# Trimming Vector-engine self-waits in the edge-group routine of the experts phase, with the step counts of its loops adjusted

A Trainium2 kernel in raw Bass, reviewed for correctness before it was run.

## The reference

~~~python
import numpy as np
import jax
import jax.numpy as jnp
def _softmax(x, axis=-1):
    return jax.nn.softmax(x, axis=axis)
def _gelu(x):
    return jax.nn.gelu(x, approximate=True)
def _silu(x):
    return jax.nn.silu(x)
def _sigmoid(x):
    return jax.nn.sigmoid(x)
def _layernorm(x, axis=-1, eps=1e-05):
    m = jnp.mean(x, axis=axis, keepdims=True)
    v = jnp.var(x, axis=axis, keepdims=True)
    return (x - m) / jnp.sqrt(v + eps)
def _scatter_add(tgt, idx, src, axis=0):
    return tgt.at[idx].add(src)
def _segment_sum(src, seg, n):
    return jax.ops.segment_sum(src, seg, n)
kernel_name = 'mk_gps_d1_gnn_r32_f3b2b7'
def setup_inputs(seed: int=0):
    np.random.seed(seed)
    _w = jnp.asarray
    def _rec_inputs():
        import jax
        import jax.numpy as jnp
        _gk = jax.random.key(seed)
        x = -0.0003713 + 1 * jax.random.normal(jax.random.fold_in(_gk, 1), (3125, 256), jnp.float32)
        src = jax.random.randint(jax.random.fold_in(_gk, 2), (50000,), 0, 3125, jnp.int32)
        dst = jnp.minimum((3125 * jax.random.uniform(jax.random.fold_in(_gk, 3), (50000,)) ** 2.0).astype(jnp.int32), 99999)
        _o = jnp.argsort(dst, stable=True)
        src = src[_o]
        dst = dst[_o]
        edge_attr_64 = -9.77346e-05 + 0.999888 * jax.random.normal(jax.random.fold_in(_gk, 12), (50000, 64), jnp.float32)
        return (x, src, dst, edge_attr_64)
    x, src, dst, edge_attr_64 = _rec_inputs()
    def _L0_gnn_setup():
        import jax, jax.numpy as jnp
        import numpy as np
        N_NODES = 50000
        N_EDGES = 25000
        IN_DIM = 256
        E_DIM = 64
        N_HEADS = 8
        OUT_DIM = 32
        NEG_SLOPE = 0.2
        key = jax.random.key(seed)
        ks = jax.random.split(key, 10)
        return {'feat': jax.random.normal(ks[0], (N_NODES, IN_DIM), dtype=jnp.float32), 'edge_attr': jax.random.normal(ks[1], (N_EDGES, E_DIM), dtype=jnp.float32), 'src': jax.random.randint(ks[2], (N_EDGES,), 0, N_NODES, dtype=jnp.int32), 'dst': jax.random.randint(ks[3], (N_EDGES,), 0, N_NODES, dtype=jnp.int32), 'W_fc': jax.random.normal(ks[4], (IN_DIM, N_HEADS * OUT_DIM), dtype=jnp.float32) * (1.0 / np.sqrt(IN_DIM)), 'W_e': jax.random.normal(ks[5], (E_DIM, N_HEADS * OUT_DIM), dtype=jnp.float32) * (1.0 / np.sqrt(E_DIM)), 'attn_h': jax.random.normal(ks[6], (N_HEADS, OUT_DIM), dtype=jnp.float32) * 0.1, 'attn_e': jax.random.normal(ks[7], (N_HEADS, OUT_DIM), dtype=jnp.float32) * 0.1, 'attn_t': jax.random.normal(ks[8], (N_HEADS, OUT_DIM), dtype=jnp.float32) * 0.1, 'bias': jnp.zeros((N_HEADS, OUT_DIM), dtype=jnp.float32)}
    _L0_gnn_all = _L0_gnn_setup()
    _L0_gnn_in = {k: v for k, v in _L0_gnn_all.items() if k in ('W_fc', 'W_e', 'attn_h', 'attn_e', 'attn_t', 'bias')}
    del _L0_gnn_all
    def _L0_mix_setup():
        import jax, jax.numpy as jnp
        import numpy as np
        A, Bc, Cc = (0.5, 1.0, 1.0)
        H = 8
        EPS = 1e-12
        def _normalize(t):
            n = jnp.linalg.norm(t, axis=-1, keepdims=True)
            return t / jnp.maximum(n, EPS)
        key = jax.random.key(seed)
        ks = jax.random.split(key, 5)
        B, N, C = (8, 64, 256)
        D = C // H
        x = jax.random.normal(ks[0], (B, N, C), dtype=jnp.float32)
        Wqkv = jax.random.normal(ks[1], (3 * H * D, C), dtype=jnp.float32) * 0.02
        bqkv = jnp.zeros((3 * H * D,), dtype=jnp.float32)
        Wproj = jax.random.normal(ks[2], (C, H * D), dtype=jnp.float32) * 0.02
        bproj = jnp.zeros((C,), dtype=jnp.float32)
        temperature = jnp.ones((1, H, 1, 1), dtype=jnp.float32)
        return {'x': x, 'Wqkv': Wqkv, 'bqkv': bqkv, 'Wproj': Wproj, 'bproj': bproj, 'temperature': temperature}
    _L0_mix_all = _L0_mix_setup()
    _L0_mix_in = {k: v for k, v in _L0_mix_all.items() if k in ('Wqkv', 'bqkv', 'Wproj', 'bproj', 'temperature')}
    del _L0_mix_all
    def _L0_ffn_setup():
        import jax, jax.numpy as jnp
        import numpy as np
        B, N, D = (16, 128, 256)
        NUM_EXPERTS, TOP_K, HEADS = (4, 2, 4)
        N_EDGES = 32768
        LN_EPS = 1e-05
        def _layernorm(x, g, b):
            mu = x.mean(-1, keepdims=True)
            var = ((x - mu) ** 2).mean(-1, keepdims=True)
            return (x - mu) * jax.lax.rsqrt(var + LN_EPS) * g + b
        def _forward(x, edge_index, W_gat, att_src, att_dst, b_gat, ln_gamma, ln_beta, W1, b1, W2, b2):
            Bc, Nc, Dc = x.shape
            M = Bc * Nc
            x_flat = x.reshape(M, Dc)
            h = (x_flat @ W_gat).reshape(M, HEADS, NUM_EXPERTS)
            loops = jnp.arange(M, dtype=edge_index.dtype)
            src = jnp.concatenate([edge_index[0], loops])
            dst = jnp.concatenate([edge_index[1], loops])
            a_src = (h * att_src).sum(-1)
            a_dst = (h * att_dst).sum(-1)
            e = jax.nn.leaky_relu(a_src[src] + a_dst[dst], negative_slope=0.2)
            e_max = jax.ops.segment_max(e, dst, num_segments=M)
            ee = jnp.exp(e - e_max[dst])
            denom = jax.ops.segment_sum(ee, dst, num_segments=M)
            alpha = ee / (denom[dst] + 1e-16)
            msg = h[src] * alpha[:, :, None]
            agg = jax.ops.segment_sum(msg, dst, num_segments=M).reshape(M, HEADS * NUM_EXPERTS) + b_gat
            scores = _layernorm(agg, ln_gamma, ln_beta).reshape(M, HEADS, NUM_EXPERTS).mean(1)
            scores = scores.reshape(Bc, Nc, NUM_EXPERTS)
            topk_s, topk_i = jax.lax.top_k(scores, TOP_K)
            w = jax.nn.softmax(topk_s, axis=-1)
            out = jnp.zeros_like(x)
            for ei in range(NUM_EXPERTS):
                g = jnp.where(topk_i == ei, w, 0.0).sum(-1)
                hh = jax.nn.gelu(x @ W1[ei] + b1[ei], approximate=False)
                out = out + g[..., None] * (hh @ W2[ei] + b2[ei])
            return out
        key = jax.random.key(seed)
        ks = jax.random.split(key, 8)
        s = 0.05
        return {'x': jax.random.normal(ks[0], (B, N, D), jnp.float32), 'W_gat': jax.random.normal(ks[1], (D, HEADS * NUM_EXPERTS), jnp.float32) * s, 'att_src': jax.random.normal(ks[2], (HEADS, NUM_EXPERTS), jnp.float32) * s, 'att_dst': jax.random.normal(ks[3], (HEADS, NUM_EXPERTS), jnp.float32) * s, 'b_gat': jnp.zeros((HEADS * NUM_EXPERTS,), jnp.float32), 'ln_gamma': jnp.ones((HEADS * NUM_EXPERTS,), jnp.float32), 'ln_beta': jnp.zeros((HEADS * NUM_EXPERTS,), jnp.float32), 'W1': jax.random.normal(ks[4], (NUM_EXPERTS, D, 2 * D), jnp.float32) * s, 'b1': jnp.zeros((NUM_EXPERTS, 2 * D), jnp.float32), 'W2': jax.random.normal(ks[5], (NUM_EXPERTS, 2 * D, D), jnp.float32) * s, 'b2': jnp.zeros((NUM_EXPERTS, D), jnp.float32), 'edge_index': jax.random.randint(ks[6], (2, N_EDGES), 0, B * N, jnp.int32)}
    _L0_ffn_all = _L0_ffn_setup()
    _L0_ffn_in = {k: v for k, v in _L0_ffn_all.items() if k in ('W_gat', 'att_src', 'att_dst', 'b_gat', 'ln_gamma', 'ln_beta', 'W1', 'b1', 'W2', 'b2', 'edge_index')}
    del _L0_ffn_all
    return {'x': x, 'src': src, 'dst': dst, 'edge_attr_64': edge_attr_64, 'L0_gnn_W_fc': _L0_gnn_in['W_fc'], 'L0_gnn_W_e': _L0_gnn_in['W_e'], 'L0_gnn_attn_h': _L0_gnn_in['attn_h'], 'L0_gnn_attn_e': _L0_gnn_in['attn_e'], 'L0_gnn_attn_t': _L0_gnn_in['attn_t'], 'L0_gnn_bias': _L0_gnn_in['bias'], 'L0_mix_Wqkv': _L0_mix_in['Wqkv'], 'L0_mix_bqkv': _L0_mix_in['bqkv'], 'L0_mix_Wproj': _L0_mix_in['Wproj'], 'L0_mix_bproj': _L0_mix_in['bproj'], 'L0_mix_temperature': _L0_mix_in['temperature'], 'L0_ffn_W_gat': _L0_ffn_in['W_gat'], 'L0_ffn_att_src': _L0_ffn_in['att_src'], 'L0_ffn_att_dst': _L0_ffn_in['att_dst'], 'L0_ffn_b_gat': _L0_ffn_in['b_gat'], 'L0_ffn_ln_gamma': _L0_ffn_in['ln_gamma'], 'L0_ffn_ln_beta': _L0_ffn_in['ln_beta'], 'L0_ffn_W1': _L0_ffn_in['W1'], 'L0_ffn_b1': _L0_ffn_in['b1'], 'L0_ffn_W2': _L0_ffn_in['W2'], 'L0_ffn_b2': _L0_ffn_in['b2'], 'L0_ffn_edge_index': _L0_ffn_in['edge_index']}
def reference(x, src, dst, edge_attr_64, L0_gnn_W_fc, L0_gnn_W_e, L0_gnn_attn_h, L0_gnn_attn_e, L0_gnn_attn_t, L0_gnn_bias, L0_mix_Wqkv, L0_mix_bqkv, L0_mix_Wproj, L0_mix_bproj, L0_mix_temperature, L0_ffn_W_gat, L0_ffn_att_src, L0_ffn_att_dst, L0_ffn_b_gat, L0_ffn_ln_gamma, L0_ffn_ln_beta, L0_ffn_W1, L0_ffn_b1, L0_ffn_W2, L0_ffn_b2, L0_ffn_edge_index):
    import jax
    import jax.numpy as jnp
    def _L0_gnn_ref(feat, edge_attr, src, dst, W_fc, W_e, attn_h, attn_e, attn_t, bias):
        import jax, jax.numpy as jnp
        import numpy as np
        N_NODES = 50000
        N_EDGES = 25000
        IN_DIM = 256
        E_DIM = 64
        N_HEADS = 8
        OUT_DIM = 32
        NEG_SLOPE = 0.2
        N = feat.shape[0]
        H, D = attn_h.shape
        ft = (feat @ W_fc).reshape(N, H, D)
        eh = jnp.einsum('nhd,hd->nh', ft, attn_h)
        et = jnp.einsum('nhd,hd->nh', ft, attn_t)
        fe = (edge_attr @ W_e).reshape(-1, H, D)
        ee = jnp.einsum('ehd,hd->eh', fe, attn_e)
        e = jax.nn.leaky_relu(eh[src] + ee + et[dst], negative_slope=NEG_SLOPE)
        e_max = jax.ops.segment_max(e, dst, num_segments=N)
        e_max = jax.lax.stop_gradient(jnp.where(jnp.isfinite(e_max), e_max, 0.0))
        ex = jnp.exp(e - e_max[dst])
        denom = jax.ops.segment_sum(ex, dst, num_segments=N)
        a = ex / denom[dst]
        msg = ft[src] * a[:, :, None]
        rst = jax.ops.segment_sum(msg, dst, num_segments=N)
        rst = rst + bias[None, :, :]
        return rst.reshape(N, H * D)
    def _L0_mix_ref(x, Wqkv, bqkv, Wproj, bproj, temperature):
        import jax, jax.numpy as jnp
        import numpy as np
        A, Bc, Cc = (0.5, 1.0, 1.0)
        H = 8
        EPS = 1e-12
        def _normalize(t):
            n = jnp.linalg.norm(t, axis=-1, keepdims=True)
            return t / jnp.maximum(n, EPS)
        B, N, C = x.shape
        D = C // H
        scale = float(D) ** 0.25
        qkv = (x @ Wqkv.T + bqkv).reshape(B, N, 3, H, D)
        qkv = jnp.transpose(qkv, (2, 0, 3, 1, 4))
        q, k, v = (qkv[0], qkv[1], qkv[2])
        q = q * scale
        v1 = jnp.concatenate([jnp.ones((B, H, N, 1), dtype=v.dtype), v], axis=-1)
        qn = _normalize(q) * (scale * temperature)
        kn = _normalize(k) * scale
        vN = v1 / N
        kv_mod = jnp.einsum('bhni,bhnj,bhne->bhije', kn, kn, vN)
        kv = jnp.einsum('bhnd,bhne->bhde', kn, vN)
        vsum = jnp.sum(vN, axis=-2)[:, :, None, :]
        y = A * jnp.einsum('bhni,bhnj,bhije->bhne', qn, qn, kv_mod) + scale ** 2 * Bc * jnp.einsum('bhnd,bhde->bhne', qn, kv) + scale ** 4 * Cc * vsum
        y_norm, y = (y[..., :1], y[..., 1:])
        y = y / y_norm
        out = jnp.transpose(y, (0, 2, 1, 3)).reshape(B, N, H * D)
        return out @ Wproj.T + bproj
    def _L0_ffn_ref(x, W_gat, att_src, att_dst, b_gat, ln_gamma, ln_beta, W1, b1, W2, b2, edge_index):
        import jax, jax.numpy as jnp
        import numpy as np
        B, N, D = (16, 128, 256)
        NUM_EXPERTS, TOP_K, HEADS = (4, 2, 4)
        N_EDGES = 32768
        LN_EPS = 1e-05
        def _layernorm(x, g, b):
            mu = x.mean(-1, keepdims=True)
            var = ((x - mu) ** 2).mean(-1, keepdims=True)
            return (x - mu) * jax.lax.rsqrt(var + LN_EPS) * g + b
        def _forward(x, edge_index, W_gat, att_src, att_dst, b_gat, ln_gamma, ln_beta, W1, b1, W2, b2):
            Bc, Nc, Dc = x.shape
            M = Bc * Nc
            x_flat = x.reshape(M, Dc)
            h = (x_flat @ W_gat).reshape(M, HEADS, NUM_EXPERTS)
            loops = jnp.arange(M, dtype=edge_index.dtype)
            src = jnp.concatenate([edge_index[0], loops])
            dst = jnp.concatenate([edge_index[1], loops])
            a_src = (h * att_src).sum(-1)
            a_dst = (h * att_dst).sum(-1)
            e = jax.nn.leaky_relu(a_src[src] + a_dst[dst], negative_slope=0.2)
            e_max = jax.ops.segment_max(e, dst, num_segments=M)
            ee = jnp.exp(e - e_max[dst])
            denom = jax.ops.segment_sum(ee, dst, num_segments=M)
            alpha = ee / (denom[dst] + 1e-16)
            msg = h[src] * alpha[:, :, None]
            agg = jax.ops.segment_sum(msg, dst, num_segments=M).reshape(M, HEADS * NUM_EXPERTS) + b_gat
            scores = _layernorm(agg, ln_gamma, ln_beta).reshape(M, HEADS, NUM_EXPERTS).mean(1)
            scores = scores.reshape(Bc, Nc, NUM_EXPERTS)
            topk_s, topk_i = jax.lax.top_k(scores, TOP_K)
            w = jax.nn.softmax(topk_s, axis=-1)
            out = jnp.zeros_like(x)
            for ei in range(NUM_EXPERTS):
                g = jnp.where(topk_i == ei, w, 0.0).sum(-1)
                hh = jax.nn.gelu(x @ W1[ei] + b1[ei], approximate=False)
                out = out + g[..., None] * (hh @ W2[ei] + b2[ei])
            return out
        return _forward(x, edge_index, W_gat, att_src, att_dst, b_gat, ln_gamma, ln_beta, W1, b1, W2, b2)
    xn = _layernorm(x, axis=-1)
    x = x + _L0_gnn_ref(xn, edge_attr_64, src, dst, L0_gnn_W_fc, L0_gnn_W_e, L0_gnn_attn_h, L0_gnn_attn_e, L0_gnn_attn_t, L0_gnn_bias) + _L0_mix_ref(xn[None], L0_mix_Wqkv, L0_mix_bqkv, L0_mix_Wproj, L0_mix_bproj, L0_mix_temperature)[0]
    x = x + _L0_ffn_ref(_layernorm(x, axis=-1)[None], L0_ffn_W_gat, L0_ffn_att_src, L0_ffn_att_dst, L0_ffn_b_gat, L0_ffn_ln_gamma, L0_ffn_ln_beta, L0_ffn_W1, L0_ffn_b1, L0_ffn_W2, L0_ffn_b2, L0_ffn_edge_index)[0]
    return x
_drawn_inputs = setup_inputs
def setup_inputs(seed=0):
    import zlib
    import numpy as np
    out = dict(_drawn_inputs(seed))
    spreads = {'L0_gnn_bias': (0.0, 0.1),
     'L0_mix_bqkv': (0.0, 0.1),
     'L0_mix_bproj': (0.0, 0.1),
     'L0_mix_temperature': (1.0, 0.6),
     'L0_ffn_b_gat': (0.0, 0.1),
     'L0_ffn_ln_gamma': (1.0, 0.2),
     'L0_ffn_ln_beta': (0.0, 0.1),
     'L0_ffn_b1': (0.0, 0.1),
     'L0_ffn_b2': (0.0, 0.1)}
    factors = {'L0_mix_Wqkv': 4.476}
    for name, (base, spread) in spreads.items():
        noise = np.random.default_rng([zlib.crc32(name.encode()), seed]).standard_normal(out[name].shape)
        drawn = base * np.exp(spread * noise) if base else spread * noise
        out[name] = jnp.asarray(drawn.astype(out[name].dtype))
    for name, factor in factors.items():
        out[name] = (out[name] * factor).astype(out[name].dtype)
    return out
~~~

## The kernel before

This version passed the check below.

Parts that the change does not touch are left out, as marked.

~~~python
from contextlib import ExitStack
import concourse.bass as bass
from concourse import mybir
F32 = mybir.dt.float32
BF16 = mybir.dt.bfloat16
I32 = mybir.dt.int32
ALU = mybir.AluOpType
ACT = mybir.ActivationFunctionType
AX_X = mybir.AxisListType.X
RMAX = bass.bass_isa.ReduceOp.max
P = 128
N = 3125
T = (N + P - 1) // P
NT = T * P
C = 256
CB = C // P
H, D = 8, 32
HALF = H // CB
E = 50000
K4 = 4
GE = K4 * P
G1 = (E + GE - 1) // GE
ED = 64
PAIRS = 8
WN = P
NW = NT + WN
TF = C + H
FF = C + 2 * H
MSG = C + 32
TAIL = 16 + D + 1
DUP = D + 16
SC = float(D) ** 0.25
# ... lines 33 to 35 left out
HC = H2 * X
R2 = HC + H2
HID = 512
HB = HID // P
EPS_LN = 1e-5
EPS_N = 1e-12
FAR = 8192.0
SPREAD = 32.0
SPREAD2 = 16.0
TINY = 1e-37
# ... lines 46 to 49 left out
class Chain:
    def __init__(self, eng, sem):
        self.eng, self.sem, self.base, self.n = eng, sem, 0, 0
    def __call__(self, ins):
        ins.then_inc(self.sem, 1)
        self.n += 1
        wait(self.eng, self.sem, self.base + self.n)
    def enter(self, i, per):
        self.start, self.per = self.base + self.n, per
        self.base, self.n = self.start + i * per, 0
# ... lines 60 to 62 left out
def prepare(nc, io, keep, dram):
    with ExitStack() as ctx:
        def sb(name, shape, dt=F32):
            return ctx.enter_context(nc.sbuf_tensor(name, shape, dt))
        def psum(name):
            return ctx.enter_context(nc.psum_tensor(name, [P, 512], F32))
        def sem(name):
            return ctx.enter_context(nc.semaphore(name))
# ... lines 71 to 107 left out
        LOADS = 7
# ... lines 109 to 163 left out
        def _(v):
# ... lines 165 to 178 left out
            with v.Fori(0, T) as t:
                step.enter(t, 3)
                step(v.bn_stats(stats[:], keep.x[:, bass.ds(t, 1), :].rearrange("p a c -> p (a c)")))
                step(v.bn_aggr(agg[:], stats[:]))
# ... lines 183 to 188 left out
            step(v.tensor_scalar(dstb[:], dstb[:], -1.0, None, ALU.mult))
            v.tensor_reduce(red[:, 4 * H:4 * H + G1 + 1], dstb[:], AX_X, ALU.max).then_inc(red_made, 1)
            v.tensor_reduce(red[:, 4 * H + G1 + 1:nred], dstf[:], AX_X, ALU.max).then_inc(red_made, 1)
            v.wait_ge(rstd_made, 1)
            def norm(t, b, before):
# ... lines 194 to 205 left out
            for n, view in enumerate((ehet[:, :, 0:H].rearrange("p t h -> p h t"),
                                      keep.ee[:].rearrange("p (t h) -> p h t", h=H))):
                v.tensor_reduce(red[:, n * H:n * H + H], view, AX_X, ALU.max).then_inc(red_made, 1)
                step(v.tensor_reduce(red[:, (n + 2) * H:(n + 3) * H], view, AX_X, ALU.min))
                v.tensor_scalar(red[:, (n + 2) * H:(n + 3) * H], red[:, (n + 2) * H:(n + 3) * H], -1.0, None,
# ... lines 211 to 223 left out
            step(v.tensor_tensor(span[:], redall[:, 4 * H + G1 + 1:nred], basef[:], ALU.subtract))
            step(v.tensor_reduce(far[:, 0:1], span[:], AX_X, ALU.max))
            step(v.tensor_tensor(spread[:], redall[:, 2 * H:3 * H], redall[:, 3 * H:4 * H], ALU.add))
            step(v.tensor_tensor(spread[:], spread[:], keep.bound[:], ALU.add))
            step(v.tensor_reduce(far[:, 1:2], spread[:], AX_X, ALU.max))
            step(v.tensor_scalar(far[:, 0:1], far[:, 0:1], float(WN - 1), None, ALU.is_gt))
            step(v.tensor_scalar(far[:, 1:2], far[:, 1:2], SPREAD, None, ALU.is_gt))
            step(v.tensor_tensor(far[:, 0:1], far[:, 0:1], far[:, 1:2], ALU.max))
            step(v.tensor_copy(keep.flag[:], far[:, 0:1]))
            step(v.tensor_tensor(keep.rel[:], dstf[:], basef[:].unsqueeze(2).broadcast_to([P, G1 + 1, K4]),
# ... lines 234 to 287 left out
def attend(nc, io, keep, dram):
    with ExitStack() as ctx:
        def sb(name, shape, dt=F32):
            return ctx.enter_context(nc.sbuf_tensor(name, shape, dt))
        def psum(name):
            return ctx.enter_context(nc.psum_tensor(name, [P, 512], F32))
        def sem(name):
            return ctx.enter_context(nc.semaphore(name))
# ... lines 296 to 300 left out
        ohT = [sb(f"ohT{b}", [P, K4, P], BF16) for b in range(2)]
        lg, lb = sb("lg", [P, K4, H]), sb("lb", [P, K4, H])
        wqkv = sb("wqkv", [P, CB, 3 * C])
        bqkv = sb("bqkv", [1, 3 * C])
# ... lines 305 to 346 left out
        def _(sp):
# ... lines 348 to 351 left out
            def load(g, b, turn):
                if turn is not None:
                    wait(sp, got_rows[b], turn * (16 * K4))
                sp.dma_start(idx[b][:], io["src"][bass.ds(g, 1), :, :].rearrange("a p k -> (a p) k")
                             ).then_inc(idx_loaded[b], 16)
                if turn is not None:
# ... lines 358 to 394 left out
        def _(v):
# ... lines 396 to 409 left out
            def logits(g, b, turn):
                wait(v, et_found, g + 1)
                wait(v, got_rows[b], turn * (16 * K4))
                tgt = psE[:, 0:K4 * H].rearrange("p (k h) -> p k h", h=H)
                v.tensor_tensor(lb[:], tgt, keep.bound[:].unsqueeze(1).broadcast_to([P, K4, H]), ALU.add)
                step(v.tensor_tensor(lg[:], tgt, keep.ee[:, bass.ds(g * (K4 * H), K4 * H)]
                                     .rearrange("p (k h) -> p k h", h=H), ALU.add))
                v.scalar_tensor_tensor(lb[:], lb[:], 0.2, lb[:], ALU.mult, ALU.max)
                step(v.tensor_tensor(lg[:], lg[:], got[b][:, :, C:TF], ALU.add))
                step(v.scalar_tensor_tensor(lg[:], lg[:], 0.2, lg[:], ALU.mult, ALU.max))
                v.tensor_tensor(lg[:], lg[:], lb[:], ALU.subtract).then_inc(logits_made, 1)
            def scale(g, b):
                wait(v, exp_made, g + 1)
# ... lines 423 to 433 left out
            def sum_squares(n, floor):
                wait(v, squared, n + 1)
                step(v.tensor_reduce(ss[:], sq[:].rearrange("p (h d) -> p h d", h=H), AX_X, ALU.add))
                v.tensor_scalar(ss[:], ss[:], floor, None, ALU.max).then_inc(ss_made, 1)
            def features(n, by, done):
                wait(v, rn_made, n + 1)
# ... lines 440 to 475 left out
            with v.Fori(1, T - 1) as t:
                step.enter(t - 1, 2 * 3 + 2 + 2 + 1)
                k_turn(t, False)
                step.leave(T - 2)
# ... lines 480 to 554 left out
            with v.Fori(1, T - 1) as t:
                step.enter(t - 1, 2 * 3 + 2 + 1 + 2 + 2 + 1)
                q_turn(t)
                step.leave(T - 2)
# ... lines 559 to 563 left out
        def _(act):
# ... lines 565 to 569 left out
            def exponent(g, b, used):
                wait(act, logits_made, g + 1)
                if used is not None:
                    wait(act, scattered, used)
                act.activation(msg[b][:, :, C:TF], lg[:], ACT.Exp).then_inc(exp_made, 1)
            def stage(n, t, before):
                if before is not None:
# ... lines 577 to 793 left out
def combine(nc, io, keep, dram):
    with ExitStack() as ctx:
        def sb(name, shape, dt=F32):
            return ctx.enter_context(nc.sbuf_tensor(name, shape, dt))
        def psum(name):
            return ctx.enter_context(nc.psum_tensor(name, [P, 512], F32))
        def sem(name):
            return ctx.enter_context(nc.semaphore(name))
# ... lines 802 to 827 left out
        def _(sp):
# ... lines 829 to 833 left out
            sp.wait_ge(h_copied, T)
            sp.dma_start(dram.source.rearrange("(t p) c -> p t c", p=P), keep.h[:, :, 0:R2]).then_inc(stored, 16)
            sp.wait_ge(stored, 16)
        @block.gpsimd
# ... lines 838 to 874 left out
        def _(v):
# ... lines 876 to 884 left out
            def join(t, b):
                wait(v, turned, t + 1)
                xr = keep.x[:, bass.ds(t, 1), :].rearrange("p a c -> p (a c)")
                step(v.tensor_scalar(rden[:], psG[b][:, C:C + H], TINY, None, ALU.max))
                step(v.reciprocal(rden[:], rden[:]))
                step(v.tensor_tensor(part[:].rearrange("p (h d) -> p h d", h=H),
# ... lines 891 to 898 left out
            with v.Fori(0, T // 2) as i:
                step.enter(i, 14)
                for b in range(2):
                    join(i * 2 + b, b)
# ... lines 903 to 918 left out
            v.wait_ge(h_copied, T)
            step(v.tensor_reduce(amax[:, 0:H2], keep.h[:, :, HC:R2].rearrange("p t h -> p h t"), AX_X, ALU.max))
            step(v.tensor_reduce(amax[:, H2:2 * H2], keep.h[:, :, HC:R2].rearrange("p t h -> p h t"), AX_X, ALU.min))
            v.tensor_scalar(amax[:, H2:2 * H2], amax[:, H2:2 * H2], -1.0, None, ALU.mult).then_inc(amax_made, 1)
            v.wait_ge(amax_all, 1)
            step(v.tensor_copy(keep.amax[:], ared[:, 0:H2].unsqueeze(1).broadcast_to([P, T, H2])))
            step(v.tensor_tensor(ared[:, 0:H2], ared[:, 0:H2], ared[:, H2:2 * H2], ALU.add))
            step(v.tensor_reduce(wide[:], ared[:, 0:H2], AX_X, ALU.max))
            step(v.tensor_scalar(wide[:], wide[:], SPREAD2, None, ALU.is_gt))
            step(v.tensor_copy(keep.flag2[:], wide[:]))
# ... lines 929 to 964 left out
def experts(nc, io, keep, dram):
    with ExitStack() as ctx:
        def sb(name, shape, dt=F32):
            return ctx.enter_context(nc.sbuf_tensor(name, shape, dt))
        def psum(name):
            return ctx.enter_context(nc.psum_tensor(name, [P, 512], F32))
        def sem(name):
            return ctx.enter_context(nc.semaphore(name))
        w1 = sb("w1", [P, X, CB, HID])
        b1 = sb("b1", [P, X * HB])
        w2 = sb("w2", [P, X, HB, C])
        b2 = sb("b2", [P, X, C])
        hid = [sb(f"hid{b}", [P, HB, P]) for b in range(2)]
        y = [sb(f"y{b}", [P, X, C]) for b in range(2)]
        ei = sb("ei", [P, 2, G2 * K4], I32)
        hi_i, lo_i = sb("hi_i", [P, G2 * K4], I32), sb("lo_i", [P, G2 * K4], I32)
        hi, lo = sb("hi", [P, G2 * K4]), sb("lo", [P, G2 * K4])
        idx = [sb(f"idx_d{b}", [P, 2 * K4], I32) for b in range(2)]
        src = [sb(f"src{b}", [P, K4, R2]) for b in range(2)]
        tgt = [sb(f"tgt{b}", [P, K4, 2 * H2]) for b in range(2)]
        oh_lo = [sb(f"oh_lo{b}", [P, K4, P]) for b in range(2)]
        oh_hi = sb("oh_hi", [P, K4, T])
        lg = sb("lg_d", [P, K4, H2])
        lb = sb("lb_d", [P, K4, H2])
        val = sb("val", [P, K4, R2])
        rows = [sb(f"rows{b}", [P, K4, T * R2]) for b in range(2)]
        zero = sb("zero_d", [P, 512])
        psA = psum("psA")
        ps1 = [psum(f"ps1{b}") for b in range(2)]
        ps2 = [psum(f"ps2{b}") for b in range(2)]
        loaded, split_made, v_step, filled = sem("loaded_d"), sem("split_made"), sem("v_step_d"), sem("filled_d")
        idx_loaded = [sem(f"idx_loaded_d{b}") for b in range(2)]
        found = [sem(f"found{b}") for b in range(2)]
        lg_made, ex_made, rows_made, rows_summed = sem("lg_made"), sem("ex_made"), sem("rows_made"), sem("rows_summed")
        taken = sem("taken")
        up_done, act_done, down_done, y_made = sem("up_done"), sem("act_done"), sem("down_done"), sem("y_made")
        y_stored = [sem(f"y_stored{b}") for b in range(2)]
        block = ctx.enter_context(nc.Block())
        @block.sync
        def _(sp):
            sp.dma_start(ei[:], io["edges2"]).then_inc(loaded, 16)
            sp.dma_start(w1[:], io["W1"].rearrange("x (c p) n -> p x c n", p=P)).then_inc(loaded, 16)
            sp.dma_start(w2[:], io["W2"].rearrange("x (c p) n -> p x c n", p=P)).then_inc(loaded, 16)
            sp.dma_start(b1[:], io["b1"]).then_inc(loaded, 16)
            sp.dma_start(b2[:].rearrange("p x c -> p (x c)"), io["b2"].broadcast_to([P, X * C])).then_inc(loaded, 16)
            def load(g, b, turn):
                if turn is not None:
                    wait(sp, found[b], turn * (32 * K4))
                sp.dma_start(idx[b][:], io["idx2"][bass.ds(g, 1), :, :].rearrange("a p k -> (a p) k")
                             ).then_inc(idx_loaded[b], 16)
            def store(t, b):
                wait(sp, y_made, t * X + X)
                sp.dma_start(dram.y[bass.ds(t * P, P), :], y[b][:].rearrange("p x c -> p (x c)")
                             ).then_inc(y_stored[b], 16)
            load(0, 0, None)
            load(1, 1, None)
            with sp.Fori(0, T // 2) as i:
                for b in range(2):
                    for u in range(2):
                        load(i * 4 + 2 * b + u + 2, u, i * 2 + b + 1)
                    store(i * 2 + b, b)
            with sp.Fori(T // 2 * 2, G2 // 2 - 1) as j:
                for u in range(2):
                    load(j * 2 + 2 + u, u, j + 1)
            store(T - 1, 0)
            for b in range(2):
                sp.wait_ge(y_stored[b], 16 * ((T + 1 - b) // 2))
        @block.gpsimd
        def _(pool):
            def gather(b):
                for k in range(K4):
                    for (to, table, col) in ((src, dram.source, k), (tgt, dram.target, K4 + k)):
                        pool.indirect_dma_start(out=to[b][:, k, :], out_offset=None, in_=table,
                                                in_offset=bass.IndirectOffsetOnAxis(ap=idx[b][:, col:col + 1], axis=0)
                                                ).then_inc(found[b], 16)
            for b in range(2):
                pool.wait_ge(idx_loaded[b], 16)
                gather(b)
            with pool.Fori(1, G2 // 2) as i:
                for b in range(2):
                    wait(pool, taken, i * 2 + b - 1)
                    wait(pool, idx_loaded[b], i * 16 + 16)
                    gather(b)
        @block.vector
        def _(v):
            step = Chain(v, v_step)
            v.memset(zero[:], 0.0).then_inc(filled, 1)
            v.wait_ge(loaded, 80)
            v.tensor_scalar(hi_i[:], ei[:, 1, :], 7, None, ALU.arith_shift_right)
            step(v.tensor_scalar(lo_i[:], ei[:, 1, :], P - 1, None, ALU.bitwise_and))
            v.tensor_copy(hi[:], hi_i[:])
            step(v.tensor_copy(lo[:], lo_i[:]))
            def group(g, b, first, turn):
                cols = bass.ds(g * K4, K4)
                if not first:
                    wait(v, rows_summed, g - 1)
                v.tensor_tensor(oh_lo[b][:], keep.iota[:].unsqueeze(1).broadcast_to([P, K4, P]),
                                lo[:, cols].unsqueeze(2).broadcast_to([P, K4, P]), ALU.is_equal)
                v.tensor_tensor(oh_hi[:], keep.iota[:, 0:T].unsqueeze(1).broadcast_to([P, K4, T]),
                                hi[:, cols].unsqueeze(2).broadcast_to([P, K4, T]), ALU.is_equal)
                wait(v, found[b], turn * (32 * K4))
                step(v.tensor_tensor(lg[:], src[b][:, :, HC:R2], tgt[b][:, :, 0:H2], ALU.add))
                step(v.tensor_tensor(lb[:], tgt[b][:, :, 0:H2], tgt[b][:, :, H2:2 * H2], ALU.add))
                step(v.scalar_tensor_tensor(lg[:], lg[:], 0.2, lg[:], ALU.mult, ALU.max))
                step(v.scalar_tensor_tensor(lb[:], lb[:], 0.2, lb[:], ALU.mult, ALU.max))
                v.tensor_tensor(lg[:], lg[:], lb[:], ALU.subtract).then_inc(lg_made, 1)
                wait(v, ex_made, g + 1)
                v.tensor_tensor(val[:, :, 0:HC].rearrange("p k (h x) -> p k h x", x=X),
                                src[b][:, :, 0:HC].rearrange("p k (h x) -> p k h x", x=X),
                                val[:, :, HC:R2].unsqueeze(3).broadcast_to([P, K4, H2, X]), ALU.mult
                                ).then_inc(taken, 1)
                wait(v, taken, g + 1)
                v.tensor_tensor(rows[b][:].rearrange("p k (t r) -> p k t r", r=R2),
                                oh_hi[:].unsqueeze(3).broadcast_to([P, K4, T, R2]),
                                val[:].unsqueeze(2).broadcast_to([P, K4, T, R2]), ALU.mult).then_inc(rows_made, 1)
                wait(v, rows_made, g + 1)
            def bias(t, b, stored, part):
                if stored is not None:
                    wait(v, y_stored[b], stored)
                for x in part:
                    wait(v, down_done, t * X + x + 1)
                    v.tensor_tensor(y[b][:, x, :], ps2[x % 2][:, 0:C], b2[:, x, :], ALU.add).then_inc(y_made, 1)
            def tile(t, b, g0, first, turn, stored):
                group(g0, 0, first, turn)
                bias(t, b, stored, (0, 1))
                group(g0 + 1, 1, first, turn)
                bias(t, b, stored, (2, 3))
            tile(0, 0, 0, True, 1, None)
            tile(1, 1, 2, False, 2, None)
            with v.Fori(1, T // 2) as i:
                step.enter(i - 1, 16)
                for b in range(2):
                    tile(i * 2 + b, b, i * 4 + 2 * b, False, i * 2 + b + 1, i * 16)
                step.leave(T // 2 - 1)
            tile(T - 1, 0, 2 * T - 2, False, T, T // 2 * 16)
            with v.Fori(T, G2 // 2) as i:
                step.enter(i - T, 8)
                for u in range(2):
                    group(i * 2 + u, u, False, i + 1)
                step.leave(G2 // 2 - T)
            v.wait_ge(rows_summed, G2 + 1)
            v.tensor_copy(keep.agg[:].rearrange("p t r -> p (t r)"), psA[:, 0:T * R2])
        @block.scalar
        def _(act):
            def exponent(g):
                wait(act, lg_made, g + 1)
                if not (isinstance(g, int) and g == 0):
                    wait(act, rows_made, g)
                act.activation(val[:, :, HC:R2], lg[:], ACT.Exp).then_inc(ex_made, 1)
            def gelu(t, x):
                wait(act, up_done, t * X + x + 1)
                if not (isinstance(t, int) and t == 0 and x < 2):
                    wait(act, down_done, t * X + x - 1)
                for j in range(HB):
                    ins = act.activation(hid[x % 2][:, j, :], ps1[x % 2][:, j * P:j * P + P], ACT.Gelu,
                                         bias=b1[:, x * HB + j:x * HB + j + 1])
                ins.then_inc(act_done, 1)
            def tile(t):
                gelu(t, 0)
                exponent(t * 2)
                gelu(t, 1)
                gelu(t, 2)
                exponent(t * 2 + 1)
                gelu(t, 3)
            act.wait_ge(loaded, 80)
            tile(0)
            with act.Fori(1, T) as t:
                tile(t)
            with act.Fori(T * 2, G2) as g:
                exponent(g)
        @block.tensor
        def _(pe):
            pe.wait_ge(filled, 1)
            pe.wait_ge(loaded, 80)
            pe.matmul(psA[:, 0:T * R2], zero[:, 0:P], zero[:, 0:T * R2], start=True, stop=False,
                      skip_group_check=True)
            def add_rows(g, b):
                wait(pe, rows_made, g + 1)
                for k in range(K4):
                    last = pe.matmul(psA[:, 0:T * R2], oh_lo[b][:, k, :], rows[b][:, k, :], start=False, stop=False,
                                     skip_group_check=True)
                last.then_inc(rows_summed, 1)
            def up(t, x):
                if not (isinstance(t, int) and t == 0 and x < 2):
                    wait(pe, act_done, t * X + x - 1)
                for j in range(HB):
                    for c in range(CB):
                        last = pe.matmul(ps1[x % 2][:, j * P:j * P + P], w1[:, x, c, j * P:j * P + P],
                                         keep.xT[:, c, bass.ds(t * P, P)], start=(c == 0), stop=(c == CB - 1))
                last.then_inc(up_done, 1)
            def down(t, x):
                wait(pe, act_done, t * X + x + 1)
                if not (isinstance(t, int) and t == 0 and x < 2):
                    wait(pe, y_made, t * X + x - 1)
                for j in range(HB):
                    last = pe.matmul(ps2[x % 2][:, 0:C], hid[x % 2][:, j, :], w2[:, x, j, :], start=(j == 0),
                                     stop=(j == HB - 1))
                last.then_inc(down_done, 1)
            def tile(t):
                up(t, 0)
                up(t, 1)
                down(t, 0)
                up(t, 2)
                down(t, 1)
                add_rows(t * 2, 0)
                up(t, 3)
                down(t, 2)
                down(t, 3)
                add_rows(t * 2 + 1, 1)
            tile(0)
            with pe.Fori(1, T) as t:
                tile(t)
            with pe.Fori(T, G2 // 2) as i:
                for u in range(2):
                    add_rows(i * 2 + u, u)
            pe.matmul(psA[:, 0:T * R2], zero[:, 0:P], zero[:, 0:T * R2], start=False, stop=True,
                      skip_group_check=True).then_inc(rows_summed, 1)
def route(nc, io, keep, dram):
    with ExitStack() as ctx:
        def sb(name, shape, dt=F32):
            return ctx.enter_context(nc.sbuf_tensor(name, shape, dt))
        def sem(name):
            return ctx.enter_context(nc.semaphore(name))
        bg, gam, bet = sb("bg", [P, HC]), sb("gam", [P, HC]), sb("bet", [P, HC])
        lg, lb, ex = sb("lg_e", [P, T, H2]), sb("lb_e", [P, T, H2]), sb("ex_e", [P, T, H2])
        own = sb("own", [P, T, HC])
        num, sq = sb("num", [P, T, HC]), sb("sq_e", [P, T, HC])
        den = sb("den", [P, T, H2])
        mean, var, rstd, half = sb("mean", [P, T]), sb("var", [P, T]), sb("rstd_e", [P, T]), sb("half_e", [P, T])
        sc, rank, beat = sb("sc", [P, T, X]), sb("rank", [P, T, X]), sb("beat", [P, T])
        top, gate, total = sb("top", [P, T]), sb("gate", [P, T, X]), sb("total", [P, T])
        y = [sb(f"y_e{b}", [P, X, C]) for b in range(2)]
        loaded, v_step, ex_in, ex_out = sem("loaded_e"), sem("v_step_e"), sem("ex_in"), sem("ex_out")
        half_made, var_made, rstd_made = sem("half_made"), sem("var_made_e"), sem("rstd_made_e")
        y_loaded = [sem(f"y_loaded{b}") for b in range(2)]
        summed, stored = sem("summed"), sem("stored_e")
        block = ctx.enter_context(nc.Block())
# ... lines 1202 to 1232 left out
        def _(act):
            act.wait_ge(ex_in, 1)
            act.activation(ex[:], lg[:], ACT.Exp).then_inc(ex_out, 1)
            act.wait_ge(ex_in, 2)
            act.activation(gate[:], sc[:], ACT.Exp).then_inc(ex_out, 1)
        @block.vector
        def _(v):
# ... lines 1240 to 1244 left out
            hd = keep.h
            tt(lg[:], hd[:, :, HC:R2], hd[:, :, R2:R2 + H2], ALU.add)
            tt(lb[:], hd[:, :, R2:R2 + H2], keep.amax[:], ALU.add)
            step(v.scalar_tensor_tensor(lg[:], lg[:], 0.2, lg[:], ALU.mult, ALU.max))
            step(v.scalar_tensor_tensor(lb[:], lb[:], 0.2, lb[:], ALU.mult, ALU.max))
            v.tensor_tensor(lg[:], lg[:], lb[:], ALU.subtract).then_inc(ex_in, 1)
            v.wait_ge(ex_out, 1)
            tt(own[:].rearrange("p t (h x) -> p t h x", x=X), hd[:, :, 0:HC].rearrange("p t (h x) -> p t h x", x=X),
               ex[:].unsqueeze(3).broadcast_to([P, T, H2, X]), ALU.mult)
            tt(num[:], keep.agg[:, :, 0:HC], own[:], ALU.add)
            tt(den[:], keep.agg[:, :, HC:R2], ex[:], ALU.add)
            step(v.tensor_scalar(den[:], den[:], 1e-16, None, ALU.add))
            step(v.reciprocal(den[:], den[:]))
# ... lines 1258 to 1274 left out
            for a in range(X):
                for o in range(X):
                    if o != a:
                        tt(beat[:], sc[:, :, o], sc[:, :, a], ALU.is_ge if o < a else ALU.is_gt)
                        tt(rank[:, :, a], rank[:, :, a], beat[:], ALU.add)
            step(v.tensor_reduce(top[:], sc[:], AX_X, ALU.max))
            v.tensor_tensor(sc[:], sc[:], wide(top[:], X), ALU.subtract).then_inc(ex_in, 1)
            step(v.tensor_scalar(rank[:], rank[:], 2.0, None, ALU.is_lt))
# ... lines 1283 to 1297 left out
            with v.Fori(0, T // 2) as i:
                step.enter(i, 2 * (X - 1))
                for b in range(2):
                    add_experts(i * 2 + b, b, i + 1)
                step.leave(T // 2)
            add_experts(T - 1, 0, T // 2 + 1)
def node_maximum(nc, io, keep, flag, values, targets, groups, nh, out, tag, gather=None):
    with ExitStack() as ctx:
        def sb(name, shape, dt=F32):
            return ctx.enter_context(nc.sbuf_tensor(name + tag, shape, dt))
        def sem(name):
            return ctx.enter_context(nc.semaphore(name + tag))
# ... lines 1310 to 1315 left out
        ps = [ctx.enter_context(nc.psum_tensor(f"psM{j}{tag}", [P, 512], F32)) for j in range(banks)]
# ... lines 1317 to 1357 left out
        def _(v):
            on = v.value_load(flag, min_val=0, max_val=1)
            with v.If(on > 0):
# ... lines 1361 to 1365 left out
                with v.Fori(0, groups) as g:
                    step.enter(g, K4 * (2 + banks))
                    if gather:
                        wait(v, rows_in, g * (16 * K4) + 16 * K4)
# ... lines 1370 to 1384 left out
                    with v.Fori(0, T) as w:
# ... lines 1386 to 1391 left out
                        wait(v, taken, inner + 2)
                        v.tensor_reduce(best[:], cand[:], AX_X, ALU.max).then_inc(taken, 1)
                        wait(v, taken, inner + 3)
                        to = out[:, bass.ds(w, 1), :].rearrange("p a h -> p (a h)")
                        v.tensor_tensor(to, to, best[:], ALU.max).then_inc(taken, 1)
                        wait(v, taken, inner + 4)
                    v.memset(cols[:, 0:1], 0.0).then_inc(done, 1)
                    wait(v, done, g + 2)
                    step.leave(groups)
def attend_any(nc, io, keep, dram):
    flag = keep.flag[0:1, 0:1]
    with ExitStack() as ctx:
        def sb(name, shape, dt=F32):
            return ctx.enter_context(nc.sbuf_tensor(name, shape, dt))
        def sem(name):
            return ctx.enter_context(nc.semaphore(name))
# ... lines 1408 to 1415 left out
        def _(sp):
            on = sp.value_load(flag, min_val=0, max_val=1)
            with sp.If(on > 0):
                with sp.Fori(0, G1) as g:
                    wait(sp, used, g + 1)
                    sp.dma_start(sidx[:], io["src"][bass.ds(g, 1), :, :].rearrange("a p k -> (a p) k")
                                 ).then_inc(idx_in, 16)
        @block.gpsimd
# ... lines 1424 to 1437 left out
        def _(v):
            on = v.value_load(flag, min_val=0, max_val=1)
            with v.If(on > 0):
                step = Chain(v, v_step)
                step(v.tensor_copy(basef[:], keep.base[:]))
                step(v.tensor_tensor(keep.rel[:], keep.rel[:],
                                     basef[:].unsqueeze(2).broadcast_to([P, G1 + 1, K4]), ALU.add))
                v.tensor_scalar(didx[:], keep.rel[:], 0.0, None, ALU.max).then_inc(used, 1)
                v.wait_ge(used, 1)
                with v.Fori(0, G1) as g:
                    step.enter(g, 2)
                    v.tensor_copy(dcol[:], didx[:, bass.ds(g, 1), :].rearrange("p a k -> p (a k)")
                                  ).then_inc(dcol_made, 1)
# ... lines 1451 to 1453 left out
                    step(v.tensor_tensor(e, e, trow[:], ALU.add))
                    v.scalar_tensor_tensor(e, e, 0.2, e, ALU.mult, ALU.max).then_inc(used, 1)
                    wait(v, used, g + 2)
                    step.leave(G1)
    node_maximum(nc, io, keep, flag, keep.ee, keep.rel, G1, H, keep.nmax[:], "_n")
    with ExitStack() as ctx:
        def sb(name, shape, dt=F32):
            return ctx.enter_context(nc.sbuf_tensor(name, shape, dt))
        def psum(name):
            return ctx.enter_context(nc.psum_tensor(name, [P, 512], F32))
        def sem(name):
            return ctx.enter_context(nc.semaphore(name))
        sidx, dcol = sb("sidx_g", [P, K4], I32), sb("dcol_g", [P, K4], I32)
        dclip = sb("dclip", [P, K4])
        srow, mrow, msg = sb("srow_g", [P, K4, TF]), sb("mrow_g", [P, K4, H]), sb("msg_g", [P, K4, MSG])
        lg, shift, rel, oh = sb("lg_g", [P, K4, H]), sb("shift", [P, T]), sb("rel_g", [P, K4]), sb("oh_g", [P, K4, P])
        ps = psum("psS_g")
        v_step, idx_in, rows_in, dcol_made, used = (sem("v_stepg"), sem("idx_ing"), sem("rows_ing"), sem("dcol_madeg"),
# ... lines 1472 to 1477 left out
        def _(sp):
            on = sp.value_load(flag, min_val=0, max_val=1)
            with sp.If(on > 0):
                sp.dma_start(dram.nmax.rearrange("(t p) h -> p t h", p=P), keep.nmax[:]).then_inc(stored, 16)
                sp.wait_ge(stored, 16)
                with sp.Fori(0, G1) as g:
                    wait(sp, used, g + 1)
                    sp.dma_start(sidx[:], io["src"][bass.ds(g, 1), :, :].rearrange("a p k -> (a p) k")
                                 ).then_inc(idx_in, 16)
        @block.gpsimd
# ... lines 1488 to 1504 left out
        def _(act):
            on = act.value_load(flag, min_val=0, max_val=1)
            with act.If(on > 0):
                with act.Fori(0, G1) as g:
                    wait(act, lg_made, g + 1)
                    act.activation(msg[:, :, C:TF], lg[:], ACT.Exp).then_inc(ex_made, 1)
        @block.tensor
        def _(pe):
# ... lines 1513 to 1525 left out
        def _(v):
            on = v.value_load(flag, min_val=0, max_val=1)
            with v.If(on > 0):
# ... lines 1529 to 1534 left out
                with v.Fori(0, G1) as g:
                    step.enter(g, 3)
                    dst = keep.rel[:, bass.ds(g, 1), :].rearrange("p a k -> p (a k)")
                    step(v.tensor_scalar(dclip[:], dst, 0.0, None, ALU.max))
                    v.tensor_copy(dcol[:], dclip[:]).then_inc(dcol_made, 1)
                    wait(v, rows_in, g * (32 * K4) + 32 * K4)
                    e = keep.ee[:, bass.ds(g * (K4 * H), K4 * H)].rearrange("p (k h) -> p k h", h=H)
                    step(v.tensor_tensor(lg[:], e, mrow[:], ALU.subtract))
                    v.tensor_scalar(lg[:], lg[:], 0.0, None, ALU.min).then_inc(lg_made, 1)
                    wait(v, ex_made, g + 1)
                    step(v.tensor_tensor(msg[:, :, 0:C].rearrange("p k (h d) -> p k h d", d=D),
# ... lines 1546 to 1566 left out
def route_bound(nc, io, keep, dram):
    with ExitStack() as outer:
        tgt = outer.enter_context(nc.sbuf_tensor("targets2", [P, G2, K4], F32))
        ei = outer.enter_context(nc.sbuf_tensor("targets2_i", [P, 2, G2 * K4], I32))
        with ExitStack() as ctx:
            loaded = ctx.enter_context(nc.semaphore("loaded_t"))
# ... lines 1573 to 1577 left out
            def _(v):
                v.wait_ge(loaded, 16)
                v.tensor_copy(tgt[:].rearrange("p g k -> p (g k)"), ei[:, 1, :])
        node_maximum(nc, io, keep, keep.flag2[0:1, 0:1], None, tgt, G2, H2, keep.nmax[:, :, 0:H2], "_r",
                     gather=(io["idx2"], dram.source, R2, HC))
    with ExitStack() as ctx:
        def sem(name):
            return ctx.enter_context(nc.semaphore(name))
# ... lines 1586 to 1588 left out
        def _(v):
            on = v.value_load(keep.flag2[0:1, 0:1], min_val=0, max_val=1)
            with v.If(on > 0):
                v.tensor_tensor(keep.amax[:], keep.nmax[:, :, 0:H2], keep.h[:, :, HC:R2], ALU.max)
            v.memset(keep.flag[:], 0).then_inc(made, 1)
        @block.sync
        def _(sp):
            sp.dma_start(dram.target[:, 0:H2].rearrange("(t p) c -> p t c", p=P), keep.h[:, :, R2:R2 + H2]
                         ).then_inc(stored, 16)
            sp.wait_ge(made, 1)
# ... lines 1599 to 1601 left out
class Keep:
    def __init__(self, nc, ctx):
        def sb(name, shape, dt=F32):
            return ctx.enter_context(nc.sbuf_tensor(name, shape, dt))
# ... lines 1606 to 1621 left out
        self.amax = sb("amax_k", [P, T, H2])
        self.agg = sb("agg_k", [P, T, R2])
class Scratch:
    def __init__(self, nc):
        self.table = nc.dram_tensor("source_table", [NT, TF], F32).ap()
        self.et = nc.dram_tensor("target_scores", [NW, 3 * H], BF16).ap()
        self.etf = nc.dram_tensor("target_scores_f", [NT, H], F32).ap()
        self.nmax = nc.dram_tensor("node_maxima", [NT, H], F32).ap()
        self.source = nc.dram_tensor("source_table2", [NT, R2], F32).ap()
        self.target = nc.dram_tensor("target_scores2", [NT, 2 * H2], F32).ap()
        self.y = nc.dram_tensor("expert_out", [NT, X * C], F32).ap()
# ... lines 1633 to 1643 left out
def kernel(**inputs):
# ... lines 1645 to 1649 left out
    def pad(v, rows, value=0):
        return np.concatenate([v, np.full((rows - v.shape[0],) + v.shape[1:], value, v.dtype)])
    src = pad(a["src"], (G1 + 1) * GE).reshape(G1 + 1, K4, P).transpose(0, 2, 1)
    dst = pad(a["dst"], (G1 + 1) * GE, -1).reshape(G1 + 1, K4, P).transpose(2, 0, 1)
    pairs = (T + 1) * PAIRS
    edge = pad(a["edge_attr_64"], pairs * 2 * P).reshape(pairs, 2, P, ED).transpose(1, 3, 0, 2).reshape(2 * ED, pairs * P)
    e2 = a["L0_ffn_edge_index"].reshape(2, G2, K4, P)
    arrays = {
        "x": pad(a["x"], NT),
        "src": src, "dst": dst, "edge": edge,
        "W_fc": a["L0_gnn_W_fc"], "W_e": a["L0_gnn_W_e"],
        "attn_h": a["L0_gnn_attn_h"].reshape(1, C), "attn_e": a["L0_gnn_attn_e"].reshape(1, C),
# ... lines 1662 to 1675 left out
    io = {k: nc.dram_tensor(f"in_{k}", v.shape, _mybir.dt.from_np(v.dtype), kind="ExternalInput").ap()
          for k, v in arrays.items()}
    io["out"] = nc.dram_tensor("out", (NT, C), _mybir.dt.float32, kind="ExternalOutput").ap()
# ... lines 1679 to 1682 left out
~~~

## The change

The change shortens the Vector engine's critical path in `experts`, where each of the 64 edge groups ran through a chain of completion waits. The two independent chains on `lg` and `lb` now share one wait per stage, because a later instruction's completion covers the earlier one on the same engine. The wait on the group's own `rows_made` is dropped, so the next bias add or one-hot build can issue behind the large `rows` multiply. The per-trip counts given to `step.enter` are halved to match.

~~~diff
--- before.py
+++ after.py
@@ -1062,11 +1062,11 @@
                                 lo[:, cols].unsqueeze(2).broadcast_to([P, K4, P]), ALU.is_equal)
                 v.tensor_tensor(oh_hi[:], keep.iota[:, 0:T].unsqueeze(1).broadcast_to([P, K4, T]),
                                 hi[:, cols].unsqueeze(2).broadcast_to([P, K4, T]), ALU.is_equal)
                 wait(v, found[b], turn * (32 * K4))
-                step(v.tensor_tensor(lg[:], src[b][:, :, HC:R2], tgt[b][:, :, 0:H2], ALU.add))
+                v.tensor_tensor(lg[:], src[b][:, :, HC:R2], tgt[b][:, :, 0:H2], ALU.add)
                 step(v.tensor_tensor(lb[:], tgt[b][:, :, 0:H2], tgt[b][:, :, H2:2 * H2], ALU.add))
-                step(v.scalar_tensor_tensor(lg[:], lg[:], 0.2, lg[:], ALU.mult, ALU.max))
+                v.scalar_tensor_tensor(lg[:], lg[:], 0.2, lg[:], ALU.mult, ALU.max)
                 step(v.scalar_tensor_tensor(lb[:], lb[:], 0.2, lb[:], ALU.mult, ALU.max))
                 v.tensor_tensor(lg[:], lg[:], lb[:], ALU.subtract).then_inc(lg_made, 1)
                 wait(v, ex_made, g + 1)
                 v.tensor_tensor(val[:, :, 0:HC].rearrange("p k (h x) -> p k h x", x=X),
@@ -1076,9 +1076,8 @@
                 wait(v, taken, g + 1)
                 v.tensor_tensor(rows[b][:].rearrange("p k (t r) -> p k t r", r=R2),
                                 oh_hi[:].unsqueeze(3).broadcast_to([P, K4, T, R2]),
                                 val[:].unsqueeze(2).broadcast_to([P, K4, T, R2]), ALU.mult).then_inc(rows_made, 1)
-                wait(v, rows_made, g + 1)
             def bias(t, b, stored, part):
                 if stored is not None:
                     wait(v, y_stored[b], stored)
                 for x in part:
@@ -1091,15 +1090,15 @@
                 bias(t, b, stored, (2, 3))
             tile(0, 0, 0, True, 1, None)
             tile(1, 1, 2, False, 2, None)
             with v.Fori(1, T // 2) as i:
-                step.enter(i - 1, 16)
+                step.enter(i - 1, 8)
                 for b in range(2):
                     tile(i * 2 + b, b, i * 4 + 2 * b, False, i * 2 + b + 1, i * 16)
                 step.leave(T // 2 - 1)
             tile(T - 1, 0, 2 * T - 2, False, T, T // 2 * 16)
             with v.Fori(T, G2 // 2) as i:
-                step.enter(i - T, 8)
+                step.enter(i - T, 4)
                 for u in range(2):
                     group(i * 2 + u, u, False, i + 1)
                 step.leave(G2 // 2 - T)
             v.wait_ge(rows_summed, G2 + 1)
~~~

## The check

The check is the build for the chip, then a run in the instruction-level simulator with its race detector on. The run must end, and the outputs must be finite and agree with the reference within bounds. The ways it can end:

A. it passes
B. a data race: two accesses to the same memory (SBUF, PSUM or DRAM) that nothing orders, a PSUM bank conflict among them
C. a semaphore race: a wait that different increments can meet, or an increment or clear that is not ordered with a wait and can change what the wait sees
D. deadlock or hang: instructions wait on each other for ever, whether the build finds the cycle, the simulator stops, or the run times out
E. NaN or inf turns up in an output or on the way
F. wrong values: finite, but they differ from the reference by more than the check allows
G. a read of memory that was never written or still holds another tile's data, or an access out of bounds
H. the build refuses the kernel: no space, an operand or instruction that the hardware rules do not allow, or a check of the builder such as low-precision accumulation
I. the chip stops the program with an error

## The review, before the run

Only the Vector stream of `experts` changes, so the question is which orderings the removed waits carried.

**`lg` and `lb` stages.** The add into `lg` no longer steps, but the add into `lb` behind it does. The wait on `v_step` therefore comes after both, provided one engine completes in order. The passing `attend` code relies on the same thing: `v.tensor_tensor(lb[:], tgt, ...)` is unstepped, the `lg` add is stepped, and then `lb` is read. The second pair works the same way before `v.tensor_tensor(lg[:], lg[:], lb[:], ALU.subtract)`. Safe.

**Step counts.** A group now has 2 steps, a `tile` 4, and a trip of the first loop 8, matching `step.enter(i - 1, 8)`. The tail loop runs two groups, 4 steps, matching `step.enter(i - T, 4)`. T = 25 and G2 = 64. The loops cover tiles 2..23 and groups 50..63, with 11 and 7 trips, matching both `leave` calls. No wait asks for more than is incremented.

**`rows_made` on other engines.** The increment stays. PE still waits for `g + 1` in `add_rows`, and ScalarE still waits for `g` in `exponent`. Nothing new can deadlock.

**`val`.** The `rows` multiply of group g reads all of `val`. ScalarE overwrites `val[:, :, HC:R2]` for group g+1 only after `wait(act, rows_made, g)` with its own g, so after that multiply. Vector overwrites the other columns only after `ex_made`, which follows that wait. Safe without the removed wait.

**`rows[b]` and `oh_lo[b]`.** Both have two buffers. `wait(v, rows_summed, g - 1)` means groups 0..g-2 are summed, which includes the last user of the same b. Safe.

**`src`, `tgt`.** The gather into a buffer waits `taken` for the group that last used it. `taken` is on the `val` multiply, after the logit adds have completed. Safe.

**`lg`, `lb` across groups.** The subtract feeds `lg_made`, ScalarE reads, and `ex_made` returns to Vector before the next group. Safe.

**`oh_hi`.** This deserves the least trust. It has one buffer: `oh_hi = sb("oh_hi", [P, K4, T])`. The last instruction of group g reads `oh_hi[:].unsqueeze(3)...` while writing `rows`. The second instruction of group g+1 writes all of `oh_hi`. The deleted `wait(v, rows_made, g + 1)` was the only semaphore between the two.

Other waits do not replace it. At group g+1, `rows_summed >= g` covers groups 0..g-1, one short. After the even group 2t, `bias` waits for `down_done` up to t*4+2, and PE issues those two downs before `add_rows(t * 2, 0)`. After the odd group it waits for downs 2 and 3, which precede `add_rows(t * 2 + 1, 1)`. In the tail loop no bias lies between, so the write follows the read almost at once. The ScalarE path through `ex_made` comes only after `oh_hi` has been overwritten. The next `step` also comes after it.

What remains is Vector program order. For a write after a read, an in-order engine should give right values, and the simulated numbers would probably agree. The Trainium skill's VectorE page measures only same-engine read-after-write as unsafe without a semaphore. A detector that demands the earlier access's completion before a conflicting access would still report this pair. The passing code shown has no clear unsemaphored write-after-read on Vector that would prove tolerance, and its single-buffered scratch is usually waited for first.

**Rest.** Shapes, dtypes, arithmetic and PSUM use are unchanged. Every tile is still written before it is read. The final copy of `psA` still waits for `G2 + 1` = 65.

Chances: A 0.41, B 0.53, C 0.01, D 0.01, E 0.005, F 0.02, G 0.005, H 0.005, I 0.005.

Forecast: B.

## The result

The version failed with a data race.

~~~text
RaceCondition: Single-core race (core 0)
WRITE(oh_hi) without proper synchronization with prior op READ(oh_hi) which is DVE instruction #1986, but this WRITE is only synchronized with DVE instructions through #1985.
Prior Instruction I-4621 : DVE TensorTensor wait:S[taken]>=1 out=[dt.float32@rows0_set:[[2000, 128], [1, 2000]]] in=[dt.float32@oh_hi_set:[[100, 128], [1, 100], [0, 20]], dt.float32@val_set:[[80, 128], [20, 4], [0, 25], [1, 20]]] op=AluOpType.mult  update:S[rows_made]++1
Current Instruction I-4627 : DVE TensorTensor out=[dt.float32@oh_hi_set:[[100, 128], [1, 100]]] in=[dt.float32@iota_set:[[128, 128], [0, 4], [1, 25]], dt.float32@hi_set+4:[[256, 128], [1, 4], [0, 25]]] op=AluOpType.is_equal 
~~~

## The repair

A later version passed the same check. Against the failing version:

~~~diff
--- before.py
+++ after.py
@@ -1054,18 +1054,20 @@
             step(v.tensor_scalar(lo_i[:], ei[:, 1, :], P - 1, None, ALU.bitwise_and))
             v.tensor_copy(hi[:], hi_i[:])
             step(v.tensor_copy(lo[:], lo_i[:]))
             def group(g, b, first, turn):
                 cols = bass.ds(g * K4, K4)
                 if not first:
                     wait(v, rows_summed, g - 1)
                 v.tensor_tensor(oh_lo[b][:], keep.iota[:].unsqueeze(1).broadcast_to([P, K4, P]),
                                 lo[:, cols].unsqueeze(2).broadcast_to([P, K4, P]), ALU.is_equal)
+                if not (isinstance(g, int) and g == 0):
+                    wait(v, rows_made, g)
                 v.tensor_tensor(oh_hi[:], keep.iota[:, 0:T].unsqueeze(1).broadcast_to([P, K4, T]),
                                 hi[:, cols].unsqueeze(2).broadcast_to([P, K4, T]), ALU.is_equal)
                 wait(v, found[b], turn * (32 * K4))
                 v.tensor_tensor(lg[:], src[b][:, :, HC:R2], tgt[b][:, :, 0:H2], ALU.add)
                 step(v.tensor_tensor(lb[:], tgt[b][:, :, 0:H2], tgt[b][:, :, H2:2 * H2], ALU.add))
                 v.scalar_tensor_tensor(lg[:], lg[:], 0.2, lg[:], ALU.mult, ALU.max)
                 step(v.scalar_tensor_tensor(lb[:], lb[:], 0.2, lb[:], ALU.mult, ALU.max))
                 v.tensor_tensor(lg[:], lg[:], lb[:], ALU.subtract).then_inc(lg_made, 1)
                 wait(v, ex_made, g + 1)
~~~

## Why

**The fault.** `oh_hi` has a single buffer: `oh_hi = sb("oh_hi", [P, K4, T])`. The last instruction of `group` multiplies `oh_hi[:].unsqueeze(3).broadcast_to([P, K4, T, R2])` by `val` into `rows[b]`. The second instruction of the next `group` rewrites all of `oh_hi`. Before the change, `wait(v, rows_made, g + 1)` at the end of `group` made the Vector engine wait for that multiply. The change deleted the line, and no other wait replaces it.

**The message, decoded.**
- The prior instruction waits on `S[taken]>=1` and writes `rows0_set`. `wait(v, taken, g + 1)` with value 1 gives g = 0, so it is group 0's rows multiply.
- The current instruction reads `hi_set+4`. `cols` starts at `g * K4`, so 4 means g = 1, and this is group 1's one-hot build.
- "only synchronized with DVE instructions through #1985" fits the wait on `taken`. Its increment sits on the `val` multiply, directly before the rows multiply #1986. Vector had observed completion up to there and no further.

**Why nothing in between orders the pair.** `tile(0, 0, 0, True, 1, None)` passes `first` to both of its groups, so group 1 skips the `rows_summed` wait altogether. Between the two groups, `bias` waits for `down_done` of x = 0 and 1. On PE, `down(t, 0)` and `down(t, 1)` stand before `add_rows(t * 2, 0)`, so they say nothing about group 0's `rows_made`. On ScalarE they need only the first two `gelu` calls, and these stand before `exponent(t * 2 + 1)`, the call that waits for group 0's `rows_made`.

The same hole recurs in later trips. At group g, `wait(v, rows_summed, g - 1)` covers groups 0 to g-2. After an odd group, downs 2 and 3 stand before `add_rows(t * 2 + 1, 1)`. The tail loop has no `bias` at all. The tool reported only the first pair.

**The repair.** `wait(v, rows_made, g)` stands directly before the `oh_hi` build. `rows_made` rises once per group, so at group g the value g means that the rows multiplies of groups 0 to g-1 are complete. At the reported place that is `rows_made` at 1, which group 0 supplies. The increment comes from an earlier Vector instruction, so the wait cannot block for ever.

This is a true completion order between the read and the write, so it cures the pair and does not merely hide it from the check. The guard on integer g = 0 skips only the first group, which has no earlier reader. Every later group takes the wait, those in the two `Fori` loops included.

The wait is placed later than the deleted one. `bias` and the `oh_lo[b]` build can still issue behind the multiply. They are safe there: `oh_lo[b]` has two buffers and is read by PE under `rows_summed`, and `bias` touches neither `oh_hi` nor `rows`.

**What has nothing to do with it.** The unstepped `lg` add and `lg` max and the new counts 8 and 4 in `step.enter` stay in the repaired version, which passed. The dropped wait's other possible duties, over `val` and `rows[b]`, are held by ScalarE's `wait(act, rows_made, g)` and by `rows_summed`.

**Not settled.** The run stopped at the race, so whether the failing version's values agreed with the reference is not known. A second buffer for `oh_hi` may be another repair; it was not run.

## On a chip

Probably only the checker objects, though no chip run is shown. The Trainium skill's PSUM page calls the Vector queue strict FIFO, and its VectorE page measures only same-engine read-after-write as stale, a hazard that one intervening Vector op removes; here the pair is write-after-read with at least the `oh_lo[b]` build between. No page states that such a pair is safe without a semaphore.

## The review in hindsight

The review forecast B and named the exact pair. The deciding step was to ask, for each buffer, what the deleted wait had been ordering: `oh_hi` "has one buffer", and the deleted wait "was the only semaphore between the two". It then checked `rows_summed`, `down_done` and `ex_made` as substitutes and rejected each by its count or by code order, instead of resting on Vector program order.

One detail was left out. `tile(0, 0, 0, True, 1, None)` hands `first` to both groups, so where the race was reported group 1 has no `rows_summed` wait. The review's count still holds there, because with g = 0 that wait would ask for 0 and order nothing. The conclusion is unchanged.

The review left 0.41 on A because it found no passing example that showed how the checker treats a same-engine write after a read. The run answers that: the checker wants the reader's completion observed.

## What to carry to other kernels

When a self-wait is removed from an engine's stream, list every buffer that the waited instruction reads as well as those it writes, and find who next overwrites each one and who next reads those it writes. Do the same for earlier instructions on that engine whose completion the wait also covered. A single-buffered scratch tile that one Vector instruction reads and another rewrites in the next trip, as with `oh_hi` here, needs the reader's completion observed, because this race detector did not accept Vector program order for such a write after a read. A wait that counts one group short, or a chain through another engine that ends before the right increment, is no substitute. Moving the wait down to the overwriting instruction passed the check and leaves the unrelated instructions in between ahead of the wait; the gain in time was not measured here.
